# A change to a kernel

A Trainium2 kernel in Tile for eight cores. Each change is traced through the code before it is run; then its result is given, and at the end why.

## The inputs

From the reference program:

~~~python
kernel_name = 'mk_macaron_d1_jaxref_r2_6da5e8'
~~~

The reference program's inputs, by name, type and shape, before any split over the cores:

~~~text
L0_attn_x: bfloat16 [8, 1024, 512]
L0_attn_Wq: bfloat16 [512, 512]
L0_attn_bq: bfloat16 [512]
L0_attn_Wk: bfloat16 [512, 512]
L0_attn_bk: bfloat16 [512]
L0_attn_Wv: bfloat16 [512, 512]
L0_attn_bv: bfloat16 [512]
L0_attn_Wo: bfloat16 [512, 512]
L0_attn_bo: bfloat16 [512]
L0_ffn_w_router: bfloat16 [512, 32]
L0_ffn_w_gate: bfloat16 [32, 512, 512]
L0_ffn_w_up: bfloat16 [32, 512, 512]
L0_ffn_w_down: bfloat16 [32, 512, 512]
~~~

## The kernel

This version passes the check below. Parts that the changes do not touch are left out, as marked.

~~~python
import numpy as np
import concourse.bass as bass
import concourse.tile as tile
from concourse import mybir, replica_groups
from concourse.replica_groups import CoreAddress
F32 = mybir.dt.float32
F16 = mybir.dt.float16
BF16 = mybir.dt.bfloat16
I32 = mybir.dt.int32
U32 = mybir.dt.uint32
ALU = mybir.AluOpType
ACT = mybir.ActivationFunctionType
AX = mybir.AxisListType
GROUPS = [list(range(8))]
T, D, E, C = 8192, 512, 32, 320
MS = 108
CS = 3 * MS
EPS = 1e-5
# ... lines 19 to 25 left out
def _consts():
    p = np.arange(128)
    j = np.arange(8)
    c = np.arange(CS)
    slot = (c % MS) * 3 + c // MS
    slot = np.where(slot < C, slot, -1)
    e = np.arange(E)
    f32 = np.concatenate(
        [
            np.tile(e - 64.0, (128, 1)),
            np.tile((e % 4) * 8 * CS + (e // 4) * CS, (128, 1)),
        ],
# ... lines 38 to 44 stand in the diff
        [
            (p[:, None] < p[None, :]),
            np.ones((128, 128)),
            np.eye(128),
            np.tile(slot, (128, 1)),
            tid1,
            tid2,
            np.tile(e - 64.0, (128, 8)),
# ... lines 53 to 55 left out
    ).astype(np.float16)
    r, a = p[:32] // 4, p[:32] % 4
    s4 = (a[:, None] == np.arange(4)[None, :]).astype(np.float16)
    sel = np.concatenate([s4, s4 * (1024.0 * r[:, None])], 1).astype(np.float16)
    mask = np.repeat((np.arange(8)[None, :] < np.arange(8)[:, None])[:, :, None], 128, 2)
    inv = 1.0 / 10000.0 ** (np.arange(0, 32, 2, dtype=np.float32) / 32)
    fr = np.arange(1024, dtype=np.float32)[None, :] * inv[:, None]
    ang = np.tile(fr, (8, 1))
    rope = np.stack([np.cos(ang), np.sin(ang)], 1).astype(np.float16)
    return f32, f16, sel, mask.astype(np.float16), rope
def kernel(tc, ins, outs):
    nc = tc.nc
    from contextlib import ExitStack
    x_in = ins["L0_attn_x"]
    xflat = x_in.rearrange("b t d -> (b t) d") if hasattr(x_in, "rearrange") else x_in[:, :, :].rearrange("b t d -> (b t) d")
    out = outs[0]
    pid = nc.partition_id()
    cf32, cf16, csel, cmask, crope = _consts()
    import ml_dtypes
    with ExitStack() as st:
# ... lines 76 to 81 stand in the diff
                out=x0[:, 4 * h : 4 * h + 4, :],
                in_=x_in[bass.ds(pid, 1), 512 * h : 512 * h + 512, :].rearrange("b (j p) d -> p (b j) d", p=128),
            )
        kf16 = cp.tile([128, cf16.shape[1]], F16, name="kf16")
        nc.scalar.dma_start(out=kf16[:], in_=nc.inline_tensor(cf16, name="kf16c")[:, :])
        wr = cp.tile([128, 4, E], BF16, name="wr")
        nc.scalar.dma_start(out=wr[:], in_=ins["L0_ffn_w_router"][:, :].rearrange("(k p) e -> p k e", p=128))
        kf32 = cp.tile([128, 64], F32, name="kf32")
        nc.scalar.dma_start(out=kf32[:], in_=nc.inline_tensor(cf32, name="kf32c")[:, :])
        ksel = cp.tile([32, 8], F16, name="ksel")
        nc.scalar.dma_start(out=ksel[:], in_=nc.inline_tensor(csel, name="kselc")[:, :])
        kmask = cp.tile([8, 128], F16, name="kmask")
        nc.sync.dma_start(
            out=kmask[:],
            in_=nc.inline_tensor(cmask, name="kmaskc")[bass.ds(pid, 1), :, :].rearrange("b r p -> (b r) p"),
        )
        U, ones, ident = kf16[:, 0:128], kf16[:, 128:256], kf16[:, 256:384]
        slotc = kf16[:, 384 : 384 + CS]
        tids = [kf16[:, 384 + CS + 256 * i : 384 + CS + 256 * (i + 1)] for i in range(2)]
        o = 384 + CS + 512
        eio = kf16[:, o : o + 256].rearrange("p (j e) -> p j e", e=E)
        perm = kf16[:, o + 256 : o + 384]
        rbase = kf32[:, 32:64].unsqueeze(1).to_broadcast([128, 8, 32])
# ... lines 105 to 158 stand in the diff
                scalar1=-0.5,
                scalar2=1597463007.0,
# ... lines 161 to 173 stand in the diff
                    in0=src(i),
                    scalar1=mv[:rows, i, 0:1],
                    scalar2=y[:rows, i : i + 1],
# ... lines 177 to 182 stand in the diff
                for k in range(4):
                    nc.tensor.transpose(
                        pt[:, k, :rows], src[:rows, i, 128 * k : 128 * k + 128], ident[:rows, :rows]
                    )
                eng = nc.scalar.copy if i % 2 == 0 else nc.vector.tensor_copy
# ... lines 188 to 241 stand in the diff
                for s in range(1, 8):
                    nc.tensor.matmul(
                        prb[:, s * E : 256], lhsT=ones, rhs=OHf[:, : (8 - s) * E], start=False, stop=False
                    )
                nc.tensor.matmul(
                    pr,
                    lhsT=kmask[:],
                    rhs=call[:].unsqueeze(1).to_broadcast([8, 8, E]),
# ... lines 250 to 252 left out
                LT = sp.tile([128, 8, E], F16, name=f"LT{l}")
                nc.vector.tensor_tensor(
                    out=LT[:], in0=OH[:], in1=tids[l].rearrange("p (j e) -> p j e", e=E), op=ALU.mult
                )
                t2 = sp.tile([128, 8, E], F32, name=f"t2{l}")
                nc.vector.tensor_tensor(
                    out=t2[:], in0=pr.rearrange("p (j e) -> p j e", e=E), in1=OH[:], op=ALU.mult
                )
# ... lines 261 to 267 stand in the diff
                    )
                    nc.tensor.matmul(
                        ptab[0:32, 0:CS], lhsT=LT[:, j, :], rhs=OP[:, j, :], start=(j == 0), stop=(j == 7)
                    )
                tab = sp.tile([32, CS], F16, name=f"tab{l}")
                nc.vector.tensor_copy(out=tab[:], in_=ptab[0:32, 0:CS])
                tin = sp.tile([32, CS], F16, name=f"tin{l}")
                with tc.collective(replica_groups=GROUPS, shared_outs=[tin[:]], sems=1) as cc:
                    inc = cc.remote_dma_broadcast_einops(
                        tin[:], tab[:], remote_sem=cc.sems[0], rearrange="R (S a) f -> S (R a) f"
                    )
                    cc.wait_inc(cc.sems[0], inc, acquire=[tin[:]])
                ind = sp.tile([32, CS], F16, name=f"ind{l}")
                nc.vector.tensor_scalar(out=ind[:], in0=tin[:], scalar1=1.0, scalar2=None, op0=ALU.min)
                pib = bank("yp")
                pidx = pib[:, 0:12].rearrange("p (i a) -> p i a", a=4)
                for i in range(3):
                    cols = slice(i * MS, (i + 1) * MS)
                    nc.tensor.matmul(pidx[:MS, i, :], lhsT=tin[:, cols], rhs=ksel[:, 0:4], start=True, stop=False)
                    nc.tensor.matmul(pidx[:MS, i, :], lhsT=ind[:, cols], rhs=ksel[:, 4:8], start=False, stop=True)
                gi = sp.tile([128, 3, 4], I32, name=f"gi{l}")
                nc.vector.tensor_scalar(
                    out=gi[:MS], in0=pidx[:MS], scalar1=-1.0, scalar2=0.0, op0=ALU.add, op1=ALU.max
                )
# ... lines 292 to 304 stand in the diff
                gate = sp.tile([128, 8], F32, name=f"gate{l}")
                nc.vector.tensor_reduce(out=gate[:], in_=L[:], axis=AX.X, op=ALU.add)
                nc.vector.reciprocal(out=gate[:], in_=gate[:])
                acc = sp.tile([128, 8], F32, name=f"acc{l}")
                nc.vector.tensor_scalar(
                    out=acc[:], in0=pos[:], scalar1=float(C), scalar2=0.5, op0=ALU.is_lt, op1=ALU.mult
                )
                nc.vector.tensor_tensor(out=gate[:], in0=gate[:], in1=acc[:], op=ALU.mult)
                nc.vector.tensor_tensor(out=t2[:], in0=OH[:], in1=rbase, op=ALU.mult)
                rowf = sp.tile([128, 8], F32, name=f"rowf{l}")
                nc.vector.tensor_reduce(out=rowf[:], in_=t2[:], axis=AX.X, op=ALU.add)
                posc = sp.tile([128, 8], F32, name=f"posc{l}")
                nc.vector.tensor_scalar(
                    out=posc[:], in0=pos[:], scalar1=float(C - 1), scalar2=None, op0=ALU.min
                )
                nc.vector.tensor_tensor(out=rowf[:], in0=rowf[:], in1=posc[:], op=ALU.add)
                rowi = sp.tile([128, 8], I32, name=f"rowi{l}")
                nc.vector.tensor_copy(out=rowi[:], in_=rowf[:])
                yv = ytab[l][:, :].rearrange("(a r p i) d -> a r p (i d)", a=4, r=8, i=3)
# ... lines 324 to 332 stand in the diff
                    transpose_tiles(pp, xgn, 3, MS, xT, lambda i: MS * i)
                    hT = hp.tile([128, 4, CS], BF16, name="hT")
                    for mf in range(4):
                        gp = bank("gp")
                        up = bank("up")
                        for w, ps in ((wg, gp), (wu, up)):
                            for k in range(4):
                                nc.tensor.matmul(
                                    ps[:, 0:CS],
                                    lhsT=w[:, a, k, 128 * mf : 128 * mf + 128],
                                    rhs=xT[:, k, :],
                                    start=(k == 0),
                                    stop=(k == 3),
                                )
                        sg = hp.tile([128, CS], BF16, name="sg")
                        nc.scalar.activation(out=sg[:], in_=gp[:, 0:CS], func=ACT.Silu)
                        nc.vector.tensor_tensor(out=hT[:, mf, :], in0=up[:, 0:CS], in1=sg[:], op=ALU.mult)
                    yS = hp.tile([128, 3, D], BF16, name="yS")
# ... lines 351 to 357 stand in the diff
                                start=(k == 0),
# ... lines 359 to 371 stand in the diff
                        out=gy[:, j, :],
                        out_offset=None,
                        in_=ytab[l][:, :],
                        in_offset=bass.IndirectOffsetOnAxis(ap=rowi[:, j : j + 1], axis=0),
                    )
                    fin(j, gy, gate)
# ... lines 378 to 421 stand in the diff
                    for k in range(4):
                        nc.tensor.matmul(
                            pm[:],
                            lhsT=wT[n][:, k, 128 * g : 128 * g + 128],
                            rhs=xaT[:, k, cs],
                            start=(k == 0),
                            stop=(k == 3),
                        )
                    q0 = wk.tile([128, 512], F16, name="q0")
                    nc.scalar.activation(
                        out=q0[:], in_=pm[:], func=ACT.Identity, bias=bqkf[:, bi, g : g + 1], scale=1.0
                    )
                    pr = pp.tile([128, 512], F32, name="pr")
                    nc.tensor.matmul(pr[:], lhsT=perm, rhs=q0[:], start=True, stop=True)
                    ta = wk.tile([128, 512], F16, name="ta")
                    tb = wk.tile([128, 512], F16, name="tb")
                    nc.vector.tensor_tensor(out=ta[:], in0=q0[:], in1=cossin[:, 0, cs], op=ALU.mult)
                    nc.vector.tensor_tensor(out=tb[:], in0=pr[:], in1=cossin[:, 1, cs], op=ALU.mult)
                    nc.vector.tensor_tensor(out=dst[:, g, cs], in0=ta[:], in1=tb[:], op=ALU.add)
                for h in range(2):
                    qk("k", kT, 1, 0, h)
                for h in range(2):
                    qk("q", qT, 0, 0, h)
# ... lines 445 to 451 stand in the diff
                            rhs=kT[32 * hd : 32 * hd + 32, 0, 512 * h : 512 * h + 512],
                            start=True,
                            stop=True,
                            tile_position=(32 * hd, 0),
                        )
                        nc.vector.tensor_reduce(
                            out=mx[:, 2 * hd + h : 2 * hd + h + 1], in_=ps[:], axis=AX.X, op=ALU.max
                        )
                m4 = ap_.tile([128, 4], F32, name="m4")
                nc.vector.tensor_reduce(
                    out=m4[:], in_=mx[:].rearrange("p (a b) -> p a b", b=2), axis=AX.X, op=ALU.max
                )
                m1 = ap_.tile([128, 1], F32, name="m1")
# ... lines 465 to 491 stand in the diff
                    qc, g, kp = steps[n]
                    cs = slice(256 * qc, 256 * qc + 256)
                    sl = [pss.tile([128, 2, 2, 256], F32, name="s2") for _ in range(2)]
                    for kk in range(2):
                        kt = 2 * kp + kk
                        for hd in range(4):
                            r0 = 32 * hd
                            nc.tensor.matmul(
                                sl[hd // 2][:, hd % 2, kk, :],
                                lhsT=kT[r0 : r0 + 32, g, 128 * kt : 128 * kt + 128],
                                rhs=qT[r0 : r0 + 32, g, cs],
# ... lines 503 to 507 left out
                    for s in sl:
                        P = pP.tile([128, 2, 2, 256], BF16, name="P")
                        nc.scalar.activation(out=P[:], in_=s[:], func=ACT.Exp, bias=cneg[:, 0:1], scale=sc)
                        P_of[n].append(P)
                def accum(n):
                    qc, g, kp = steps[n]
                    cs = slice(256 * qc, 256 * qc + 256)
                    if kp == 0:
                        av_of[g] = psa.tile([128, 2, 256], F32, name="av")
                    av = av_of[g]
                    P = P_of.pop(n)
                    for w in range(2):
                        for kk in range(2):
                            kt = 2 * kp + kk
                            for hd in range(4):
                                r0 = 32 * hd
                                hc = 128 * g + r0
                                nc.tensor.matmul(
                                    av[r0 : r0 + 32, w, :],
                                    lhsT=v[:, kt, hc : hc + 32] if w == 0 else ones[:, 0:32],
                                    rhs=P[hd // 2][:, hd % 2, kk, :],
                                    start=(w == 0 and kt == 0),
                                    stop=(w == 1 and kt == 7),
# ... lines 531 to 573 stand in the diff
            return halves[h][:]
        node = lambda arm, r: replica_groups.logical_to_physical_core_id(
            arm.logical - arm.logical % 8 + r, arm.node_id_4
        )
        shared = [t[:] for t in lands + halves]
        with tc.collective(replica_groups=GROUPS, shared_outs=shared, sems=2) as cc:
            for arm in tc.SwitchCoreId([mybir.EngineType.Pool], n=128):
                r = arm.logical % 8
                masks = [replica_groups.get_dma_mask_from_physical(node(arm, s), node(arm, 0)) for s in range(8)]
                dst = CoreAddress.from_physical(node(arm, 0))
                if not r:
                    cc.wait_entry_barrier(synchronizes=shared)
                for h in range(2):
                    if r:
                        cc.remote_dma(
                            slot(r, h).rearrange("p j d -> p (j d)"),
                            fo[:, 4 * h : 4 * h + 4, :].rearrange("p j d -> p (j d)"),
                            remote_sem=cc.sems[h],
                            pid=dst.pnc,
                            routing_id=dst.rid,
                            dma_engine_mask=masks[r],
                        )
                    else:
                        cc.wait_inc(
                            cc.sems[h],
                            sum(bin(x).count("1") for x in masks[1:]),
                            acquire=[slot(s, h) for s in range(1, 8)],
                        )
        with tc.If(pid == 0):
            for h in range(2):
                for r in range(8):
                    src = fo[:, 4 * h : 4 * h + 4, :] if r == 0 else slot(r, h)
                    nc.sync.dma_start(
                        out=out[r, 512 * h : 512 * h + 512, :].rearrange("(j p) d -> p j d", p=128), in_=src
                    )
~~~

## The check

Each version is built for the chip and then run in the instruction-level simulator with its race detector on. The run must end, and the outputs must be finite and agree with the reference within bounds. A version can fail by a data race, a semaphore race, a deadlock, NaN or inf, wrong values, a read of memory that it has not written, or a refusal by the build. The simulator fills memory that was never written with NaN and refuses most reads of bytes that still belong to an earlier tile. Tile gives a tile its slot at its first write; tiles of one tag take their slots in the order in which the code first writes them, while other ready work may be reordered; a deadlock over slots is found when the kernel is built. The race detector takes semaphore waits and drains, with what follows from them, as order. Queue order serves between TensorE's matmuls and transposes, except in the row-tile case below; on another engine it does not order a compute instruction's write after an earlier compute instruction's read, whatever the distance. It also counts as data races, when nothing orders them, two engines on one PSUM bank and 32-partition quadrant, reads included; two matmuls from different row tiles of one tiling mode into one bank and quadrant; and two Pool instructions in which different Q7 cores both read or both write the same 16 partitions, the cores being counted from each operand's start partition. A wait on an engine's compute instruction covers its earlier compute instructions. Most reads of SBUF or PSUM bytes last written under another tensor's name are refused, padding included.

## Change 1, to the kernel above

~~~diff
--- before.py
+++ after.py
@@ -38,7 +38,7 @@
         1,
     ).astype(np.float32)
     tid1 = np.repeat(j[None, :] * 128 + p[:, None] + 1, E, axis=1)
-    tid2 = np.repeat(p[:, None] * 8 + j[None, :] + 1, E, axis=1)
+    tid2 = np.repeat((j // 2)[None, :] * 256 + p[:, None] * 2 + (j % 2)[None, :] + 1, E, axis=1)
     perm = np.where((p[None, :] % 32 < 16) & (p[:, None] == p[None, :] + 16), -1.0, 0.0)
     perm = perm + ((p[None, :] % 32 >= 16) & (p[:, None] == p[None, :] - 16))
     f16 = np.concatenate(
@@ -76,6 +76,8 @@
         cp = st.enter_context(tc.tile_pool(name="const", bufs=1))
         wp = st.enter_context(tc.tile_pool(name="wts", bufs=1))
         big = st.enter_context(tc.tile_pool(name="big", bufs=1))
+        xpool = st.enter_context(tc.tile_pool(name="xpool", bufs=1))
+        lnp = st.enter_context(tc.tile_pool(name="lnp", bufs=2))
         x0 = big.tile([128, 8, D], BF16, name="x0")
         for h in range(2):
             nc.sync.dma_start(
@@ -105,54 +107,80 @@
         wg = wp.tile([128, 4, 4, D], BF16, name="wg")
         wu = wp.tile([128, 4, 4, D], BF16, name="wu")
         wd = wp.tile([128, 4, 4, D], BF16, name="wd")
-        for a in range(4):
+        def load_expert(a, w, n):
+            nc.sync.dma_start(
+                out=w[:, a, :, :], in_=ins[f"L0_ffn_w_{n}"][a, :, :].rearrange("(k p) f -> p k f", p=128)
+            )
+        for a in range(2):
             for w, n in ((wg, "gate"), (wu, "up"), (wd, "down")):
+                load_expert(a, w, n)
+        wnat = xpool.tile([128, 4, 4, D], BF16, name="x2")
+        identb = cp.tile([128, 128], BF16, name="identb")
+        bqk = cp.tile([128, 2, 4], BF16, name="bqk")
+        brow = cp.tile([128, 2, D], BF16, name="brow")
+        cossin = cp.tile([128, 2, 1024], F16, name="cossin")
+        bqkf = cp.tile([128, 2, 4], F32, name="bqkf")
+        epst = cp.tile([128, 1], F32, name="epst")
+        nc.vector.memset(epst[:], EPS)
+        wT = {n: wp.tile([128, 4, D], BF16, name=f"wT{n}") for n in ("q", "k", "v", "o")}
+        def late_loads(after):
+            for a in range(2, 4):
+                for w, n in ((wg, "gate"), (wu, "up"), (wd, "down")):
+                    after(w[0:1, a, 0, 0:1])
+                    load_expert(a, w, n)
+            for i, n in enumerate(("q", "k", "v", "o")):
+                after(wnat[0:1, i, 0, 0:1])
                 nc.sync.dma_start(
-                    out=w[:, a, :, :], in_=ins[f"L0_ffn_w_{n}"][a, :, :].rearrange("(k p) f -> p k f", p=128)
-                )
-        wnat = {}
-        natpool = st.enter_context(tc.tile_pool(name="nat", bufs=1))
-        for n in ("q", "k", "v", "o"):
-            wnat[n] = natpool.tile([128, 4, D], BF16, name=f"wn{n}")
-            nc.sync.dma_start(out=wnat[n][:], in_=ins[f"L0_attn_W{n}"][:, :].rearrange("(k p) d -> p k d", p=128))
-        identb = cp.tile([128, 128], BF16, name="identb")
-        nc.sync.dma_start(
-            out=identb[:], in_=nc.inline_tensor(np.eye(128).astype(ml_dtypes.bfloat16), name="identbc")[:, :]
-        )
-        bqk = cp.tile([128, 2, 4], BF16, name="bqk")
-        nc.sync.dma_start(out=bqk[:, 0, :], in_=ins["L0_attn_bq"][:].rearrange("(k p) -> p k", p=128))
-        nc.sync.dma_start(out=bqk[:, 1, :], in_=ins["L0_attn_bk"][:].rearrange("(k p) -> p k", p=128))
-        brow = cp.tile([128, 2, D], BF16, name="brow")
-        nc.sync.dma_start(out=brow[:, 0, :], in_=ins["L0_attn_bv"][:].unsqueeze(0).to_broadcast([128, D]))
-        nc.sync.dma_start(out=brow[:, 1, :], in_=ins["L0_attn_bo"][:].unsqueeze(0).to_broadcast([128, D]))
-        cossin = cp.tile([128, 2, 1024], F16, name="cossin")
-        nc.sync.dma_start(out=cossin[:], in_=nc.inline_tensor(crope, name="ropec")[:, :, :])
-        bqkf = cp.tile([128, 2, 4], F32, name="bqkf")
-        wT = {n: wp.tile([128, 4, D], BF16, name=f"wT{n}") for n in ("q", "k", "v", "o")}
+                    out=wnat[:, i, :, :], in_=ins[f"L0_attn_W{n}"][:, :].rearrange("(k p) d -> p k d", p=128)
+                )
+            after(identb[0:1, 0:1])
+            nc.sync.dma_start(
+                out=identb[:], in_=nc.inline_tensor(np.eye(128).astype(ml_dtypes.bfloat16), name="identbc")[:, :]
+            )
+            after(cossin[0:1, 0, 0:1])
+            nc.sync.dma_start(out=cossin[:], in_=nc.inline_tensor(crope, name="ropec")[:, :, :])
+            after(brow[0:1, 0, 0:1])
+            nc.sync.dma_start(out=brow[:, 0, :], in_=ins["L0_attn_bv"][:].unsqueeze(0).to_broadcast([128, D]))
+            after(brow[0:1, 1, 0:1])
+            nc.sync.dma_start(out=brow[:, 1, :], in_=ins["L0_attn_bo"][:].unsqueeze(0).to_broadcast([128, D]))
+            for i, n in enumerate(("bq", "bk")):
+                after(bqk[0:1, i, 0:1])
+                nc.sync.dma_start(out=bqk[:, i, :], in_=ins[f"L0_attn_{n}"][:].rearrange("(k p) -> p k", p=128))
         def prep_weights(pp):
-            for i, n in enumerate(("q", "k", "v", "o")):
+            for i, n in enumerate(("v", "k", "q", "o")):
                 for kd in range(4):
                     pt = pp.tile([128, D], BF16, name="ptr")
                     for ko in range(4):
                         nc.tensor.transpose(
                             pt[:, 128 * ko : 128 * ko + 128],
-                            wnat[n][:, ko, 128 * kd : 128 * kd + 128],
+                            wnat[:, "qkvo".index(n), ko, 128 * kd : 128 * kd + 128],
                             identb[:],
                         )
                     eng = nc.vector.tensor_copy if kd % 2 else nc.scalar.copy
                     eng(out=wT[n][:, kd, :], in_=pt[:])
             nc.vector.tensor_copy(out=bqkf[:], in_=bqk[:])
-        def layernorm(sp, src, n, rows, dst, tagp):
-            st6 = sp.tile([128, n, 6], F32, name=f"st6{tagp}")
-            mv = sp.tile([128, n, 2], F32, name=f"mv{tagp}")
+        def stats(src, n, rows, tagp):
+            st6 = lnp.tile([128, n, 6], F32, name=f"st6{tagp}")
+            mv = lnp.tile([128, n, 2], F32, name=f"mv{tagp}")
             for i in range(n):
                 nc.vector.bn_stats(out=st6[:rows, i, :], in_=src(i))
             for i in range(n):
                 nc.vector.bn_aggr(out=mv[:rows, i, :], in_=st6[:rows, i, :])
-            v = sp.tile([128, n], F32, name=f"lv{tagp}")
-            y = sp.tile([128, n], F32, name=f"ly{tagp}")
-            t = sp.tile([128, n], F32, name=f"lt{tagp}")
+            return mv
+        def rstd_act(mv, n, rows, tagp):
+            y = lnp.tile([128, n], F32, name=f"ly{tagp}")
+            nc.scalar.activation(out=y[:rows], in_=mv[:rows, :, 1], func=ACT.Sqrt, bias=epst[:rows, 0:1], scale=1.0)
+            nc.vector.reciprocal(out=y[:rows], in_=y[:rows])
+            return y
+        def rstd_dve(mv, n, rows, tagp):
+            v = lnp.tile([128, n], F32, name=f"lv{tagp}")
+            y = lnp.tile([128, n], F32, name=f"ly{tagp}")
+            t = lnp.tile([128, n], F32, name=f"lt{tagp}")
+            w = lnp.tile([128, n], F32, name=f"lw{tagp}")
             nc.vector.tensor_scalar(out=v[:rows], in0=mv[:rows, :, 1], scalar1=EPS, scalar2=None, op0=ALU.add)
+            nc.vector.tensor_scalar(
+                out=w[:rows], in0=mv[:rows, :, 1], scalar1=EPS, scalar2=-0.5, op0=ALU.add, op1=ALU.mult
+            )
             nc.vector.tensor_scalar(
                 out=y[:rows].bitcast(I32),
                 in0=v[:rows].bitcast(I32),
@@ -161,13 +189,14 @@
                 op0=ALU.mult,
                 op1=ALU.add,
             )
-            nc.vector.tensor_scalar(out=v[:rows], in0=v[:rows], scalar1=-0.5, scalar2=None, op0=ALU.mult)
             for _ in range(3):
                 nc.vector.tensor_tensor(out=t[:rows], in0=y[:rows], in1=y[:rows], op=ALU.mult)
-                nc.vector.tensor_tensor(out=t[:rows], in0=t[:rows], in1=v[:rows], op=ALU.mult)
+                nc.vector.tensor_tensor(out=t[:rows], in0=t[:rows], in1=w[:rows], op=ALU.mult)
                 nc.vector.scalar_tensor_tensor(
                     out=y[:rows], in0=t[:rows], scalar=1.5, in1=y[:rows], op0=ALU.add, op1=ALU.mult
                 )
+            return y
+        def norm_dve(src, dst, n, rows, mv, y):
             for i in range(n):
                 nc.vector.tensor_scalar(
                     out=dst(i),
@@ -177,6 +206,19 @@
                     op0=ALU.subtract,
                     op1=ALU.mult,
                 )
+        def norm_act(src, dst, n, rows, mv, y, tagp):
+            nb = lnp.tile([128, n], F32, name=f"nb{tagp}")
+            nc.vector.scalar_tensor_tensor(
+                out=nb[:rows], in0=mv[:rows, :, 0], scalar=-1.0, in1=y[:rows], op0=ALU.mult, op1=ALU.mult
+            )
+            for i in range(n):
+                nc.scalar.activation(
+                    out=dst(i),
+                    in_=src(i),
+                    func=ACT.Identity,
+                    bias=nb[:rows, i : i + 1],
+                    scale=y[:rows, i : i + 1],
+                )
         def transpose_tiles(pp, src, n, rows, dst, col):
             for i in range(n):
                 pt = pp.tile([128, 4, 128], F16, name="ptr")
@@ -188,54 +230,49 @@
                 eng(out=dst[:, :, col(i) : col(i) + rows], in_=pt[:, :, :rows])
         ytab = [nc.dram_tensor(f"ytab{l}", [4 * 8 * CS, D], BF16) for l in range(2)]
         xall = nc.dram_tensor("xall", [T, D], F16)
-        def moe(l, xn, xnT, gather_src, fin, extra):
+        def route_a(l, sp, lg, cnt, flag):
+            m = sp.tile([128, 8], F32, name=f"mx{l}")
+            nc.vector.tensor_reduce(out=m[:], in_=lg, axis=AX.X, op=ALU.max)
+            mb = m[:].unsqueeze(2).to_broadcast([128, 8, E])
+            eq = sp.tile([128, 8, E], F16, name=f"eq{l}")
+            nc.vector.tensor_tensor(out=eq[:], in0=lg, in1=mb, op=ALU.is_equal)
+            t1 = sp.tile([128, 8, E], F16, name=f"t1{l}")
+            nc.vector.tensor_tensor(out=t1[:], in0=eq[:], in1=eio, op=ALU.mult)
+            idx = sp.tile([128, 8], F16, name=f"idx{l}")
+            nc.vector.tensor_reduce(out=idx[:], in_=t1[:], axis=AX.X, op=ALU.min)
+            OH = sp.tile([128, 8, E], F16, name=f"OH{l}")
+            nc.vector.tensor_tensor(
+                out=OH[:], in0=eio, in1=idx[:].unsqueeze(2).to_broadcast([128, 8, E]), op=ALU.is_equal
+            )
+            return m, OH
+        def counts(l, sp, OH, pc):
+            for j in range(8):
+                nc.tensor.matmul(
+                    pc[0:1, 0:E], lhsT=ones[:, 0:1], rhs=OH[:, j, :], start=(j == 0), stop=(j == 7)
+                )
+            cnt = sp.tile([1, E], F16, name=f"cnt{l}")
+            nc.vector.tensor_copy(out=cnt[:], in_=pc[0:1, 0:E])
+            call = sp.tile([8, E], F16, name=f"call{l}")
+            with tc.collective(replica_groups=GROUPS, shared_outs=[call[:]], sems=1) as cc:
+                inc = cc.remote_dma_broadcast_einops(
+                    call[:], cnt[:], remote_sem=cc.sems[0], repeat="R p f -> S (R p) f"
+                )
+                cc.wait_inc(cc.sems[0], inc, acquire=[call[:]])
+            return call
+        def moe(l, logits, gather_src, fin, extra, tail):
             with ExitStack() as ms:
                 sp = ms.enter_context(tc.tile_pool(name=f"m{l}", bufs=1))
                 hp = ms.enter_context(tc.tile_pool(name=f"h{l}", bufs=2))
-                pp = ms.enter_context(tc.tile_pool(name=f"mp{l}", bufs=2, space=bass.MemoryType.PSUM))
+                pp = ms.enter_context(
+                    tc.tile_pool(name=f"mp{l}", bufs=2, space=bass.MemoryType.PSUM, reuse_waits="tile")
+                )
                 def bank(name):
                     return pp.tile([128, 512], F32, name=name)
-                if xnT is None:
-                    xnT = sp.tile([128, 4, 1024], F16, name=f"xnT{l}")
-                    transpose_tiles(pp, xn, 8, 128, xnT, lambda i: 128 * i)
-                lgb = bank("gp")
-                lg = lgb[:, 0:256].rearrange("p (j e) -> p j e", e=E)
-                for j in range(8):
-                    for k in range(4):
-                        nc.tensor.matmul(
-                            lg[:, j, :],
-                            lhsT=xnT[:, k, 128 * j : 128 * j + 128],
-                            rhs=wr[:, k, :],
-                            start=(k == 0),
-                            stop=(k == 3),
-                        )
-                m = sp.tile([128, 8], F32, name=f"mx{l}")
-                nc.vector.tensor_reduce(out=m[:], in_=lg, axis=AX.X, op=ALU.max)
+                lg = logits(sp, pp, bank)
+                m, OH = route_a(l, sp, lg, None, None)
+                call = counts(l, sp, OH, bank("up"))
                 mb = m[:].unsqueeze(2).to_broadcast([128, 8, E])
-                eq = sp.tile([128, 8, E], F16, name=f"eq{l}")
-                nc.vector.tensor_tensor(out=eq[:], in0=lg, in1=mb, op=ALU.is_equal)
-                t1 = sp.tile([128, 8, E], F16, name=f"t1{l}")
-                nc.vector.tensor_tensor(out=t1[:], in0=eq[:], in1=eio, op=ALU.mult)
-                idx = sp.tile([128, 8], F16, name=f"idx{l}")
-                nc.vector.tensor_reduce(out=idx[:], in_=t1[:], axis=AX.X, op=ALU.min)
-                OH = sp.tile([128, 8, E], F16, name=f"OH{l}")
-                nc.vector.tensor_tensor(
-                    out=OH[:], in0=eio, in1=idx[:].unsqueeze(2).to_broadcast([128, 8, E]), op=ALU.is_equal
-                )
                 OHf = OH[:].rearrange("p j e -> p (j e)")
-                pc = bank("up")
-                for j in range(8):
-                    nc.tensor.matmul(
-                        pc[0:1, 0:E], lhsT=ones[:, 0:1], rhs=OH[:, j, :], start=(j == 0), stop=(j == 7)
-                    )
-                cnt = sp.tile([1, E], F16, name=f"cnt{l}")
-                nc.vector.tensor_copy(out=cnt[:], in_=pc[0:1, 0:E])
-                call = sp.tile([8, E], F16, name=f"call{l}")
-                with tc.collective(replica_groups=GROUPS, shared_outs=[call[:]], sems=1) as cc:
-                    inc = cc.remote_dma_broadcast_einops(
-                        call[:], cnt[:], remote_sem=cc.sems[0], repeat="R p f -> S (R p) f"
-                    )
-                    cc.wait_inc(cc.sems[0], inc, acquire=[call[:]])
                 prb = bank("yp")
                 pr = prb[:, 0:256]
                 nc.tensor.matmul(pr, lhsT=U, rhs=OHf, start=True, stop=False)
@@ -261,7 +298,7 @@
                 pos = sp.tile([128, 8], F32, name=f"pos{l}")
                 nc.vector.tensor_reduce(out=pos[:], in_=t2[:], axis=AX.X, op=ALU.add)
                 OP = sp.tile([128, 8, CS], F16, name=f"OP{l}")
-                ptab = bank("gp")
+                ptab = bank("up")
                 for j in range(8):
                     nc.vector.tensor_scalar(
                         out=OP[:, j, :], in0=slotc, scalar1=pos[:, j : j + 1], scalar2=None, op0=ALU.is_equal
@@ -292,13 +329,14 @@
                 xg = sp.tile([128, 12, D], gather_src.dtype, name=f"xg{l}")
                 for a in range(4):
                     for i in range(3):
-                        nc.gpsimd.indirect_dma_start(
+                        last = nc.gpsimd.indirect_dma_start(
                             out=xg[:MS, 3 * a + i, :],
                             out_offset=None,
                             in_=gather_src,
                             in_offset=bass.IndirectOffsetOnAxis(ap=gi[:MS, i, a : a + 1], axis=0),
                         )
-                extra(pp)
+                with tc.issue_after(last.ins):
+                    extra(pp, xg)
                 L = sp.tile([128, 8, E], F32, name=f"L{l}")
                 nc.vector.tensor_tensor(out=L[:], in0=lg, in1=mb, op=ALU.subtract)
                 nc.scalar.activation(out=L[:], in_=L[:], func=ACT.Exp)
@@ -324,9 +362,11 @@
                 for a in range(4):
                     if l == 0:
                         xgn = hp.tile([128, 3, D], F16, name="xgn")
-                        layernorm(
-                            hp, lambda i: xg[:MS, 3 * a + i, :], 3, MS, lambda i: xgn[:MS, i, :], "g"
-                        )
+                        src = lambda i: xg[:MS, 3 * a + i, :]
+                        dst = lambda i: xgn[:MS, i, :]
+                        mv = stats(src, 3, MS, "g")
+                        y = rstd_dve(mv, 3, MS, "g")
+                        norm_dve(src, dst, 3, MS, mv, y)
                     else:
                         xgn = xg[:, 3 * a : 3 * a + 3, :]
                     xT = hp.tile([128, 4, CS], F16, name="xT")
@@ -351,7 +391,7 @@
                     for i in range(3):
                         yp = bank("yp")
                         for k in range(4):
-                            nc.tensor.matmul(
+                            lastmm = nc.tensor.matmul(
                                 yp[:MS],
                                 lhsT=hT[:, k, i * MS : (i + 1) * MS],
                                 rhs=wd[:, a, k, :],
@@ -359,13 +399,15 @@
                                 stop=(k == 3),
                             )
                         eng = nc.vector.tensor_copy if i % 2 else nc.scalar.copy
-                        eng(out=yS[:MS, i, :], in_=yp[:MS])
+                        lastev = eng(out=yS[:MS, i, :], in_=yp[:MS])
                     ysrc = yS[:MS].rearrange("p i d -> p (i d)")
                     with tc.collective(replica_groups=GROUPS, shared_outs=[yv[a]], sems=1) as cc:
                         inc = cc.remote_dma_broadcast_einops(
                             yv[a], ysrc, remote_sem=cc.sems[0], repeat="R p f -> S R p f"
                         )
                         cc.wait_inc(cc.sems[0], inc, acquire=[yv[a]])
+                with tc.issue_after(lastmm.ins), tc.issue_after(lastev.ins):
+                    tail(pp)
                 gy = sp.tile([128, 8, D], BF16, name=f"gy{l}")
                 for j in range(8):
                     nc.gpsimd.indirect_dma_start(
@@ -378,44 +420,81 @@
         x1 = big.tile([128, 8, D], F32, name="x1")
         xn = big.tile([128, 8, D], F16, name="xn")
         xa = big.tile([128, 8, D], F16, name="xa")
-        with tc.tile_pool(name="ln0", bufs=1) as sp:
+        def logits0(sp, pp, bank):
             for h in range(2):
-                layernorm(sp, lambda i: x0[:, 4 * h + i, :], 4, 128, lambda i: xn[:, 4 * h + i, :], f"a{h}")
-        def fin_add(dst):
-            def fin(j, gy, gate):
-                nc.vector.scalar_tensor_tensor(
-                    out=dst[:, j, :],
-                    in0=gy[:, j, :],
-                    scalar=gate[:, j : j + 1],
-                    in1=x1[:, j, :],
-                    op0=ALU.mult,
-                    op1=ALU.add,
-                )
-            return fin
-        xh = big.tile([128, 8, D], F16, name="xh")
-        def extra1(pp):
-            nc.scalar.mul(out=xh[:].rearrange("p j d -> p (j d)"), in_=xn[:].rearrange("p j d -> p (j d)"), mul=0.5)
+                src = lambda i: x0[:, 4 * h + i, :]
+                dst = lambda i: xn[:, 4 * h + i, :]
+                mv = stats(src, 4, 128, f"a{h}")
+                y = rstd_act(mv, 4, 128, f"a{h}")
+                if h == 0:
+                    norm_act(src, dst, 4, 128, mv, y, "a")
+                else:
+                    norm_dve(src, dst, 4, 128, mv, y)
+            xnT = sp.tile([128, 4, 1024], F16, name="xnT")
+            lg = bank("gp")[:, 0:256].rearrange("p (j e) -> p j e", e=E)
+            transpose_tiles(pp, xn, 8, 128, xnT, lambda i: 128 * i)
             for j in range(8):
-                nc.gpsimd.tensor_tensor(out=x1[:, j, :], in0=xh[:, j, :], in1=x0[:, j, :], op=ALU.add)
+                for k in range(4):
+                    nc.tensor.matmul(
+                        lg[:, j, :],
+                        lhsT=xnT[:, k, 128 * j : 128 * j + 128],
+                        rhs=wr[:, k, :],
+                        start=(k == 0),
+                        stop=(k == 3),
+                    )
+            return lg
+        def add_half_norm(dst, src):
+            for j in range(8):
+                xh = lnp.tile([128, D], F16, name="xh")
+                nc.scalar.mul(out=xh[:], in_=xn[:, j, :], mul=0.5)
+                nc.gpsimd.tensor_tensor(out=dst[:, j, :], in0=xh[:], in1=src[:, j, :], op=ALU.add)
+        def extra0(pp, xg):
+            add_half_norm(x1, x0)
+            late_loads(lambda ap: nc.vector.tensor_copy(out=ap, in_=xg[0:1, 4, 0:1]))
+        def tail0(pp):
             prep_weights(pp)
-        moe(0, xn, None, xflat, fin_add(x1), extra1)
+            dummy = lnp.tile([128, 1], F32, name="dummy")
+            nc.scalar.activation(out=dummy[:], in_=epst[:], func=ACT.Sqrt)
+        def fin0(j, gy, gate):
+            nc.vector.scalar_tensor_tensor(
+                out=x1[:, j, :],
+                in0=gy[:, j, :],
+                scalar=gate[:, j : j + 1],
+                in1=x1[:, j, :],
+                op0=ALU.mult,
+                op1=ALU.add,
+            )
+            src = lambda i: x1[:, j, :]
+            mv = stats(src, 1, 128, "b")
+            y = rstd_act(mv, 1, 128, "b")
+            norm_act(src, lambda i: xa[:, j, :], 1, 128, mv, y, "b")
+        moe(0, logits0, xflat, fin0, extra0, tail0)
         PEO = {mybir.EngineType.PE, mybir.EngineType.Activation}
         sc = 1.0 / float(np.sqrt(32.0))
+        x2 = xpool.tile([128, 8, D], F32, name="x2")
+        lgS = big.tile([128, 8, E], F32, name="lgS")
         with ExitStack() as as_:
-            ap_ = as_.enter_context(tc.tile_pool(name="att", bufs=1))
-            wk = as_.enter_context(tc.tile_pool(name="attw", bufs=3))
-            for h in range(4):
-                layernorm(ap_, lambda i: x1[:, 2 * h + i, :], 2, 128, lambda i: xa[:, 2 * h + i, :], f"b{h}")
-            for j in range(8):
-                nc.gpsimd.tensor_tensor(out=x1[:, j, :], in0=x1[:, j, :], in1=brow[:, 1, :], op=ALU.add)
+            ap_ = as_.enter_context(tc.tile_pool(name="att", bufs=1, reuse_waits="tile"))
+            wk = as_.enter_context(tc.tile_pool(name="attw", bufs=3, reuse_waits="tile"))
             xaT = ap_.tile([128, 4, 1024], F16, name="xaT")
             qT = ap_.tile([128, 4, 1024], F16, name="qT")
             kT = ap_.tile([128, 4, 1024], F16, name="kT")
             v = ap_.tile([128, 8, D], F16, name="v")
             oT = ap_.tile([128, 4, 1024], F16, name="oT")
             cneg = ap_.tile([128, 1], F32, name="cneg")
-            with tc.tile_pool(name="pq1", bufs=2, space=bass.MemoryType.PSUM) as pp:
-                transpose_tiles(pp, xa, 8, 128, xaT, lambda i: 128 * i)
+            with tc.tile_pool(name="pq1", bufs=2, space=bass.MemoryType.PSUM, reuse_waits="tile") as pp:
+                for j in range(8):
+                    transpose_tiles(pp, xa[:, j : j + 1, :], 1, 128, xaT, lambda i: 128 * j)
+                    pm = pp.tile([128, 512], F32, name="pm")
+                    for k in range(4):
+                        nc.tensor.matmul(
+                            pm[:],
+                            lhsT=xaT[:, k, 128 * j : 128 * j + 128],
+                            rhs=wT["v"][:, k, :],
+                            start=(k == 0),
+                            stop=(k == 3),
+                        )
+                    nc.vector.tensor_tensor(out=v[:, j, :], in0=pm[:], in1=brow[:, 0, :], op=ALU.add)
                 def qk(n, dst, bi, g, h):
                     cs = slice(512 * h, 512 * h + 512)
                     pm = pp.tile([128, 512], F32, name="pm")
@@ -445,7 +524,7 @@
                 mx = ap_.tile([128, 8], F32, name="mx")
                 for hd in range(4):
                     for h in range(2):
-                        ps = pp.tile([128, 512], F32, name="pm")
+                        ps = pp.tile([128, 512], F32, name="smp")
                         nc.tensor.matmul(
                             ps[:],
                             lhsT=qT[32 * hd : 32 * hd + 32, 0, 0:1024:8],
@@ -465,27 +544,69 @@
                 nc.vector.tensor_reduce(out=m1[:], in_=m4[:], axis=AX.X, op=ALU.add)
                 m1h = ap_.tile([128, 1], F16, name="m1h")
                 nc.vector.tensor_scalar(out=m1h[:], in0=m1[:], scalar1=-sc / 512.0, scalar2=None, op0=ALU.mult)
-                pcn = pp.tile([128, 512], F32, name="pr")
+                pcn = pp.tile([128, 512], F32, name="smp")
                 nc.tensor.matmul(pcn[:, 0:1], lhsT=ones, rhs=m1h[:], start=True, stop=True)
                 nc.vector.tensor_copy(out=cneg[:], in_=pcn[:, 0:1])
-                for j in range(8):
-                    pm = pp.tile([128, 512], F32, name="pm")
-                    for k in range(4):
-                        nc.tensor.matmul(
-                            pm[:],
-                            lhsT=xaT[:, k, 128 * j : 128 * j + 128],
-                            rhs=wT["v"][:, k, :],
-                            start=(k == 0),
-                            stop=(k == 3),
-                        )
-                    nc.vector.tensor_tensor(out=v[:, j, :], in0=pm[:], in1=brow[:, 0, :], op=ALU.add)
                 for g in range(1, 4):
                     for n, dst, bi in (("k", kT, 1), ("q", qT, 0)):
                         for h in range(2):
                             qk(n, dst, bi, g, h)
-            with tc.tile_pool(name="ps1", bufs=3, space=bass.MemoryType.PSUM) as pss, tc.tile_pool(
-                name="ps2", bufs=2, space=bass.MemoryType.PSUM
-            ) as psa, tc.tile_pool(name="pP", bufs=6) as pP:
+                for j in range(8):
+                    nc.gpsimd.tensor_tensor(out=x1[:, j, :], in0=x1[:, j, :], in1=brow[:, 1, :], op=ALU.add)
+            xnT2 = ap_.tile([128, 4, 256], F16, name="xnT2")
+            smax = ap_.tile([128, 16], F32, name="smax")
+            smin = ap_.tile([128, 16], F32, name="smin")
+            def token_tail(psm, qc):
+                js = (2 * qc, 2 * qc + 1)
+                for j in js:
+                    po = psm.tile([128, D], F32, name="misc")
+                    for g in range(4):
+                        nc.tensor.matmul(
+                            po[:],
+                            lhsT=oT[:, g, 128 * j : 128 * j + 128],
+                            rhs=wT["o"][:, g, :],
+                            start=(g == 0),
+                            stop=(g == 3),
+                        )
+                        yield
+                    nc.vector.tensor_tensor(out=x2[:, j, :], in0=x1[:, j, :], in1=po[:], op=ALU.add)
+                src = lambda i: x2[:, js[i], :]
+                mv = stats(src, 2, 128, "c")
+                y = rstd_dve(mv, 2, 128, "c")
+                norm_dve(src, lambda i: xn[:, js[i], :], 2, 128, mv, y)
+                with tc.collective(replica_groups=GROUPS, shared_outs=[xav[qc]], sems=1) as cc:
+                    inc = cc.remote_dma_broadcast_einops(
+                        xav[qc],
+                        xn[:, js[0] : js[1] + 1, :].rearrange("p j d -> p (j d)"),
+                        remote_sem=cc.sems[0],
+                        repeat="R p f -> S R p f",
+                    )
+                    cc.wait_inc(cc.sems[0], inc, acquire=[xav[qc]])
+                for _ in range(2):
+                    yield
+                pt = psm.tile([128, 4, 2, 128], F16, name="misc")
+                for i, j in enumerate(js):
+                    for k in range(4):
+                        nc.tensor.transpose(pt[:, k, i, :], xn[:, j, 128 * k : 128 * k + 128], ident)
+                nc.vector.tensor_copy(out=xnT2[:].rearrange("p k (i c) -> p k i c", i=2), in_=pt[:])
+                yield
+                yield
+                pl = psm.tile([128, 2, E], F32, name="misc")
+                for i, j in enumerate(js):
+                    for k in range(4):
+                        nc.tensor.matmul(
+                            pl[:, i, :],
+                            lhsT=xnT2[:, k, 128 * i : 128 * i + 128],
+                            rhs=wr[:, k, :],
+                            start=(k == 0),
+                            stop=(k == 3),
+                        )
+                nc.vector.tensor_copy(out=lgS[:, js[0] : js[1] + 1, :], in_=pl[:])
+                yield
+            xav = xall[:, :].rearrange("(r q p j) d -> q r p (j d)", r=8, q=4, p=128)
+            with tc.tile_pool(name="ps1", bufs=3, space=bass.MemoryType.PSUM, reuse_waits="tile") as pss, tc.tile_pool(
+                name="ps2", bufs=1, space=bass.MemoryType.PSUM, reuse_waits="tile"
+            ) as psa, tc.tile_pool(name="pP", bufs=6, reuse_waits="tile") as pP:
                 steps = [(qc, g, kp) for qc in range(4) for g in range(4) for kp in range(4)]
                 P_of, av_of = {}, {}
                 def scores(n):
@@ -531,43 +652,54 @@
                                     tile_position=(0, r0),
                                 )
                     if kp == 3:
+                        avs = wk.tile([128, 2, 256], F32, name="avs")
+                        nc.vector.tensor_copy(out=avs[:], in_=av[:])
                         rc = wk.tile([128, 256], F32, name="rc")
-                        nc.vector.reciprocal(out=rc[:], in_=av[:, 1, :])
-                        nc.vector.tensor_tensor(out=oT[:, g, cs], in0=av[:, 0, :], in1=rc[:], op=ALU.mult)
+                        nc.vector.reciprocal(out=rc[:], in_=avs[:, 1, :])
+                        nc.vector.tensor_tensor(out=oT[:, g, cs], in0=avs[:, 0, :], in1=rc[:], op=ALU.mult)
+                        u = 4 * qc + g
+                        nc.vector.tensor_reduce(
+                            out=smax[:, u : u + 1], in_=avs[:, 1, :], axis=AX.X, op=ALU.max
+                        )
+                        nc.vector.tensor_reduce(
+                            out=smin[:, u : u + 1], in_=avs[:, 1, :], axis=AX.X, op=ALU.min
+                        )
                 with tc.manual_schedule(engines=PEO):
+                    filler, wait = iter(()), 0
                     scores(0)
                     for n in range(len(steps)):
                         if n + 1 < len(steps):
                             scores(n + 1)
                         accum(n)
-            with tc.tile_pool(name="po", bufs=3, space=bass.MemoryType.PSUM) as pp:
-                for h in range(2):
-                    for j in range(4 * h, 4 * h + 4):
-                        po = pp.tile([128, D], F32, name="po")
-                        for g in range(4):
-                            nc.tensor.matmul(
-                                po[:],
-                                lhsT=oT[:, g, 128 * j : 128 * j + 128],
-                                rhs=wT["o"][:, g, :],
-                                start=(g == 0),
-                                stop=(g == 3),
-                            )
-                        nc.vector.tensor_tensor(out=x1[:, j, :], in0=x1[:, j, :], in1=po[:], op=ALU.add)
-                    layernorm(ap_, lambda i: x1[:, 4 * h + i, :], 4, 128, lambda i: xn[:, 4 * h + i, :], f"c{h}")
-        def extra2(pp):
-            nc.scalar.mul(out=xh[:].rearrange("p j d -> p (j d)"), in_=xn[:].rearrange("p j d -> p (j d)"), mul=0.5)
-            for j in range(8):
-                nc.gpsimd.tensor_tensor(out=x1[:, j, :], in0=xh[:, j, :], in1=x1[:, j, :], op=ALU.add)
-        xav = xall[:, :].rearrange("(r p j) d -> r p (j d)", r=8, p=128)
-        with tc.collective(replica_groups=GROUPS, shared_outs=[xav], sems=1) as cc:
-            inc = cc.remote_dma_broadcast_einops(
-                xav, xn[:].rearrange("p j d -> p (j d)"), remote_sem=cc.sems[0], repeat="R p f -> S R p f"
-            )
-            cc.wait_inc(cc.sems[0], inc, acquire=[xav])
+                        if wait:
+                            wait -= 1
+                        else:
+                            next(filler, None)
+                        if n % 16 == 15:
+                            assert next(filler, None) is None
+                            filler, wait = token_tail(psa, n // 16), 2
+                    for _ in filler:
+                        pass
         fo = big.tile([128, 8, D], BF16, name="x0")
-        moe(1, xn, None, xall[:, :], fin_add(fo), extra2)
+        def fin1(j, gy, gate):
+            nc.vector.scalar_tensor_tensor(
+                out=fo[:, j, :],
+                in0=gy[:, j, :],
+                scalar=gate[:, j : j + 1],
+                in1=x2[:, j, :],
+                op0=ALU.mult,
+                op1=ALU.add,
+            )
+        moe(
+            1,
+            lambda sp, pp, bank: lgS[:],
+            xall[:, :],
+            fin1,
+            lambda pp, xg: add_half_norm(x2, x2),
+            lambda pp: None,
+        )
         lands = [wp.tile([128, 2, 8, D], BF16, name=n) for n in ("wg", "wu", "wd")]
-        halves = [natpool.tile([128, 4, D], BF16, name=f"wn{n}") for n in ("q", "k")]
+        halves = [wp.tile([128, 4, D], BF16, name=f"wT{n}") for n in ("q", "k")]
         def slot(r, h):
             if r < 7:
                 return lands[(r - 1) // 2][:, (r - 1) % 2, 4 * h : 4 * h + 4, :]
~~~

### Trace

1. Hunks in order.
- `tid2`: new token ids for layer 2.
- Pools `xpool` (bufs=1) and `lnp` (bufs=2) are added.
- Loads: experts 0 and 1 early; experts 2 and 3, `wnat` (now tag `x2`), `identb`, `cossin`, `brow` and `bqk` go to `late_loads`, each behind a one-element DVE write. `epst` is new.
- Layernorm is split into `stats`, `rstd_act`, `rstd_dve`, `norm_dve` and `norm_act`; tiles in `lnp`.
- `moe`: `route_a` and `counts` are helpers, `ptab` moves from tag `gp` to `up`, `extra` and `tail` sit in `issue_after`, PSUM pool has `reuse_waits="tile"`.
- `logits0`, `add_half_norm`, `fin0`: x1 and xa per tile j.
- Attention: `v` early, tag `smp`, `avs`, `ps2` bufs=1 with `av` and `misc`, generator `token_tail`, four `xav[qc]` collectives.
- End: `fin1`, `lgS`, `halves` in tags `wTq` and `wTk`.

2. Token ids. `"(r q p j) d -> q r p (j d)"` with r=8, q=4, p=128 leaves j=2, so `xn[p, 2q+jj]` lands in row 1024r+256q+2p+jj. The new `tid2` gives (j//2)·256+2p+j%2+1. For p=5, j=3: 256+10+1+1=268, row 267; by the map q=1, jj=1, 256+10+1=267. The maximum, 1024, is exact in F16. `pos` does not use `tids`. Ids agree.

3. PSUM counts. `moe`: gp, up, yp, ptr, two each, 8 banks. `pq1`: ptr, pm, pr, smp, two each, 8. Attention: `s2` is 4 KiB per partition, 2 banks × 3 = 6, plus `av` 1 and `misc` 1, total 8. The `misc` tile `[128, 4, 2, 128]` F16 is 2048 B, exactly one bank. All fit.

4. Does `lg` in `gp` collide with later tiles? `lg` takes one gp slot and is read last by `L`, before the expert loop is traced. `ptab` is now the second `up` tile after `pc`. The first expert's gp takes the free slot, and `L`, which frees the other, depends on no expert. No cycle.

5. Late loads. `after(w[0:1, a, 0, 0:1])` copies `xg[0:1, 4, 0:1]`, row 4 being a=1, i=1, written by a gather traced before. The DMA then overwrites the element, a write after a write that Tile tracks. Could an unloaded byte be read? `extra` is traced before the loop whose a=2 trip reads `wg`, and `tail` reads `wnat` and `identb` later still, so DMAs precede readers. `late_loads` runs only through `extra0`, so once. Loads wait for gathers and gathers wait for no late load.

6. Weights. `wnat[:, "qkvo".index(n), ...]` matches the load order q, k, v, o. The order v, k, q, o in `prep_weights` changes time only. `bqkf` is copied after both `bqk` loads.

7. `issue_after`. `lastmm` is the a=3, i=2, k=3 matmul; `lastev` is ACT, since i=2 is even. Edges go from tail instructions on PE and ACT to earlier ones, so no cycle. The `ptr` tiles of the tail are first written after those of the four experts, in code order. In `extra`, Pool adds go behind the last gather; they feed `fin`, not the gathers.

8. Layernorm. `rstd_act` gives 1/sqrt(var+eps), bias `epst` written by the memset. The Trainium skill's ScalarE page advises exactly a Sqrt ACTIVATE and VectorE's reciprocal; the measured Sqrt error of 58 ULP is far below F16 steps. `norm_act`: nb=-mean·y, then y·x+nb, right. `rstd_dve`: `w`=-0.5(v+eps), then y(1.5+w·y²), the same Newton step. Lambdas over h, a and j are called within their own trip, so none binds late.

9. `fin0`. x1[:, j] is written by Pool in `extra0` (half xn plus x0), then by DVE, then read by stats and ACT. The Pool add of `brow` comes later under Tile's dependencies. Both Pool operands start at partition 0, so each core keeps its own 16 partitions.

10. Generator count. `token_tail` yields 4+4, then 2, then 2, then 1: 13. It is made at n=15 with wait=2: n=16 and 17 count down, n=18 to 30 make 13 calls, n=31 ends it. The assertion at n=31 meets an exhausted generator, then qc=1 begins. After n=63, `for _ in filler` runs qc=3 whole. Nothing is dropped.

11. Does it read finished data? For qc=0, `oT[:, g, 0:256]` is written at n=3, 7, 11, 15, traced before the first `po`. Last trip: j=6, 7 reads columns 768 to 1023, written by n=63. All units of x2, xn and lgS for j=0..7 are written across qc=0..3.

12. Deadlock under `manual_schedule` with one slot. PE order at n=16: scores(17), then accum(16), whose new `av` waits for the `avs` copy of n=15; that needs only earlier matmuls. The second `po` waits for the x2 add of the first, which needs earlier PE work and x1. `pt` waits for DVE norms, `pl` for the `xnT2` copy. `token_tail` has no ACT instruction. Every wait points backwards; no cycle found.

13. PSUM flags and banks. In `av`, `start` on w=0, kt=0 clears the bank's bits in that quadrant, so w=1 overwrites first, as wanted. `pl` runs its two groups one after the other: the second start clears bits, not data. `scores` puts each hd in its own bank. Copy `avs` ends the bank's reading in one DVE instruction. In `smp`, a different row tile reuses a slot only after the DVE reduce of that slot. No conflict.

14. Tag `x2`: wnat is 4·4·512·2=16384 B, x2 is 8·512·4=16384 B. wnat's last reads are the transposes of `tail0`; x2 is first written in `token_tail`, whole row blocks before any read. `halves` reuse `wTq` and `wTk`, 4096 B each as needed, last read in `qk`; the entry barrier covers `shared`.

15. Collectives on `xav[qc]`: four disjoint row sets, each with its own `sems=1` and `wait_inc` acquiring that slice; moe 1's gathers follow all four. No yield lies inside the `with`. Peers trace identical code, so the order matches.

16. SBUF at attention, bytes per partition, 32 B rounding.
- const: 3232+256+256+32+256+256+32+2048+4096+32+32=10528.
- wts: 49152+16384=65536.
- big: 8192+16384+8192+8192+1024=41984.
- xpool: 16384.
- lnp: about 2016 per copy, ×2=4032.
- att: 40960+160+2048+128=43296.
- wk: (4·1024+2048)·3=18432.
- pP: 2048·6=12288.
- Sum: 212480.

The limit after the DMA scratch is about 208 KiB=212992. It fits by a few hundred B, unless the builder reserves more than that; the printed lines show no such reservation. In `moe` the sum is about 138464+40400+24000=202864, which fits.

17. `smax`, `smin` and `dummy` are written and never read; harmless. `lgS` feeds `route_a` with the same F32 values that `L` later subtracts, so the argmax is exact. `fin1` uses x2 after `add_half_norm(x2, x2)`, the same residual as before.

18. Weighing. No ordering, index or flag fault was found. The riskiest new accesses are the `token_tail` reads of `oT` and the single `misc` slot, closed by the x2 add and the in-order tracing. The remaining doubt is the SBUF margin in step 16, then the added collectives inside the manual schedule. The forecast is a pass, with a refusal for space as the likeliest failure.

Verdict before the run: it passes the check (chance of passing: 70 in 100).

### Result

The version passed the check.

## Why change 1 passed

A near version read memory that it had not written, or went out of bounds:

~~~text
concourse.bass_interp.WorkerFailure: Worker process crashed during simulation: 1 (exit code 1), 2 (exit code 1), 3 (exit code 1), 4 (exit code 1), 5 (exit code 1), 6 (exit code 1), 7 (exit code 1), 8 (exit code 1)
Worker 1 raised RuntimeError: Attempt to read data for sbuf tensor lgS_1177 (id: 158) accessed memory that's partially uninitialized
(The other workers' errors are in this exception's `raised`, and on stderr.)
~~~

From that version to this one:

~~~diff
--- before.py
+++ after.py
@@ -583,12 +583,12 @@
                     )
                     cc.wait_inc(cc.sems[0], inc, acquire=[xav[qc]])
-                for _ in range(3):
+                for _ in range(2):
                     yield
+                pt = psm.tile([128, 4, 2, 128], F16, name="misc")
                 for i, j in enumerate(js):
-                    pt = psm.tile([128, 4, 128], F16, name="misc")
                     for k in range(4):
-                        nc.tensor.transpose(pt[:, k, :], xn[:, j, 128 * k : 128 * k + 128], ident)
-                    nc.vector.tensor_copy(out=xnT2[:, :, 128 * i : 128 * i + 128], in_=pt[:])
-                    yield
+                        nc.tensor.transpose(pt[:, k, i, :], xn[:, j, 128 * k : 128 * k + 128], ident)
+                nc.vector.tensor_copy(out=xnT2[:].rearrange("p k (i c) -> p k i c", i=2), in_=pt[:])
+                yield
                 yield
                 pl = psm.tile([128, 2, E], F32, name="misc")
@@ -677,4 +677,5 @@
                             next(filler, None)
                         if n % 16 == 15:
+                            assert next(filler, None) is None
                             filler, wait = token_tail(psa, n // 16), 2
                     for _ in filler:
~~~

The place that could most easily break is the hand-fitted count of `token_tail`. At `n % 16 == 15` the generator is replaced, and whatever it has not yet run is dropped. One made at n=15 with `wait` 2 gets `next` at n=18 to 31, 14 calls.

This version has 8+2+1+1+1=13 yields. The thirteenth call, at n=30, runs the `pl` matmuls and `nc.vector.tensor_copy(out=lgS[:, js[0] : js[1] + 1, :], in_=pl[:])`. The call at n=31 ends it.

The near version had `range(3)` and a yield per transposed tile: 8+3+2+1+1=15. Fourteen calls stop at the yield before `pl`, so qc=0, 1 and 2 lost their `lgS` copies. The last generator was drained by `for _ in filler`, so j=6 and 7 were written. That fits "sbuf tensor lgS_1177" being "partially uninitialized". Merging the transposes into one `pt` and using `range(2)` removed two yields.

The added assertion takes one more step, but a bare `yield` returns None, so its test would pass on an unfinished generator too. The deciding rule is Python's generator behaviour in the code, with the checker's refusal of unwritten reads.

On a chip. No chip run of this version is shown, and a pass in the simulator leaves that open.

The trace in hindsight. The forecast was right. Step 10 decided it: 13 yields, 13 calls from n=18 to 30, exhaustion at n=31. The recount agrees.

Step 16 is false in one figure: "138464+40400+24000=202864". The printed `m0` tiles come to 40416, so the sum is 202880, still under 212992. Its attention sum, 212480, recounts correctly.

Step 8 is false in one word: the ScalarE page does not advise "exactly" what `rstd_act` does. It names VectorE's reciprocal followed by a Sqrt ACTIVATE, while the code takes the Sqrt first and the reciprocal after; the two orders give the same value up to rounding.

The result settles step 16's doubt about builder space, and step 18's about the collectives inside the manual schedule, for this checker. Step 18 named the `oT` reads and the `misc` slot as riskiest; the near run shows it was the `lgS` copy at the generator's end, which step 10 had closed.

To carry over. When a generator supplies filler work to a fixed loop and is replaced on a fixed trip, count its yields against the `next` calls it really gets, including the first wait and the replacing trip; a test that `next(g, None)` is None proves nothing when the yields are bare.
